# A change to a kernel

A Trainium2 kernel in raw Bass. Each change is traced through the code before it is run; then its result is given, and at the end why.

## The inputs

From the reference program:

~~~python
kernel_name = 'mk_macaron_d4_jaxref_r8_278f67'
~~~

The reference program's inputs, by name, type and shape:

~~~text
L0_attn_x: float32 [1, 2048, 128]
L0_attn_Wq: float32 [128, 1024]
L0_attn_Wk: float32 [128, 256]
L0_attn_Wv: float32 [128, 256]
L0_attn_Wconv: float32 [1536, 4]
L0_attn_Wa: float32 [128, 16]
L0_attn_Walpha: float32 [128, 16]
L0_attn_Wb: float32 [128, 4]
L0_attn_A_log: float32 [16]
L0_attn_dt_bias: float32 [16]
L0_attn_norm_w: float32 [64]
L0_attn_Wo: float32 [1024, 128]
L0_ffn_router_w: float32 [8, 128]
L0_ffn_router_b: float32 [8]
L0_ffn_expert_w: float32 [8, 128, 128]
L0_ffn_expert_b: float32 [8, 128]
L1_attn_W_in: float32 [128, 384]
L1_attn_b_in: float32 [384]
L1_attn_W_out: float32 [128, 128]
L1_attn_b_out: float32 [128]
L1_ffn_rw1: float32 [128, 128]
L1_ffn_rb1: float32 [128]
L1_ffn_rw2: float32 [128, 8]
L1_ffn_rb2: float32 [8]
L1_ffn_we1: float32 [8, 128, 512]
L1_ffn_be1: float32 [8, 512]
L1_ffn_we2: float32 [8, 512, 128]
L1_ffn_be2: float32 [8, 128]
L2_attn_guidance_trajectories: float32 [64, 128]
L2_ffn_router_gate: float32 [8, 128]
L2_ffn_w_gate: float32 [8, 512, 128]
L2_ffn_router_up: float32 [8, 128]
L2_ffn_w_up: float32 [8, 512, 128]
L2_ffn_router_down: float32 [8, 512]
L2_ffn_w_down: float32 [8, 128, 512]
L3_attn_a: float32 [128]
L3_attn_b: float32 [128]
L3_attn_w_out: float32 [128, 128]
L3_attn_b_out: float32 [128]
L3_ffn_router_w: float32 [128, 16]
L3_ffn_wg_r: float32 [16, 128, 32]
L3_ffn_wu_r: float32 [16, 128, 32]
L3_ffn_wd_r: float32 [16, 32, 128]
L3_ffn_wg_s: float32 [2, 128, 64]
L3_ffn_wu_s: float32 [2, 128, 64]
L3_ffn_wd_s: float32 [2, 64, 128]
~~~

## The kernel

This version passes the check below. Parts that the changes do not touch are left out, as marked.

~~~python
import numpy as np
import concourse.bass as bass
from concourse import mybir
from contextlib import ExitStack
F32 = mybir.dt.float32
BF16 = mybir.dt.bfloat16
ACT = mybir.ActivationFunctionType
ALU = mybir.AluOpType
AX = mybir.AxisListType
P = 128
D = 128
T = 2048
TB = 512
NB = T // TB
TPB = TB // P
# ... lines 16 to 20 left out
        self.sem, self.start = sem, LEAD
    def at(self, n):
        return n + (self.start + 1)
class Kit:
    def __init__(self, nc, stack):
        self.nc, self.stack = nc, stack
        self.counters = {n: Counter(stack.enter_context(nc.semaphore(n))) for n in COUNTERS}
# ... lines 28 to 33 stand in the diff
    def counter(self, name):
        return self.counters[name]
    def fresh(self, name):
        self.stage_tensors += 1
        return f"{name}_{self.stage_tensors}"
    def passed(self, counts):
        for name, n in counts.items():
            self.counters[name].start += n
class Carve:
    def __init__(self, region):
        self.region, self.used = region, 0
    def __call__(self, name, shape, dtype=F32):
        n = int(np.prod(shape[1:])) // (1 if dtype == F32 else 2)
# ... lines 47 to 54 left out
class Norm:
    def __init__(self, k, st, xn, left=0, apart=False, variance_bank=1, early=False):
        self.k, self.xn, self.left, self.early = k, xn, left, early
        self.bank1 = k.bank[variance_bank]
        self.square, self.sd = st("ln_square", [P, TB]), st("ln_sd", [P, P])
        self.apart = st("ln_apart", [P, TB]) if apart else None
        self.centred = k.counter("ln_centred")
        self.squared = k.counter("ln_squared")
        self.variance = k.counter("ln_variance")
        self.deviation = k.counter("ln_deviation")
# ... lines 65 to 68 left out
    def passed(self):
        if self.early:
            self.k.passed({"ln_copied": NB})
        self.k.passed({n: NB for n in ("ln_centred", "ln_squared", "ln_variance", "ln_deviation", "ln_inverted", "ln_spread",
                                       "ln_normed")})
    def here(self, n):
        return self.xn[:, bass.ds(n * TB + self.left, TB)]
    def pe_centre(self, pe, n):
        if self.early:
            pe.wait_ge(self.copied.sem, self.copied.at(n - 1))
        else:
            pe.wait_ge(self.normed.sem, self.normed.at(n - 1))
        pe.matmul(self.k.bank[0][:, :], self.k.centre[:, :], self.k.x[:, bass.ts(n, TB)],
                  start=True, stop=True).then_inc(self.centred.sem, 1)
    def act_square(self, act, n):
        act.wait_ge(self.centred.sem, self.centred.at(n))
        act.activation(self.square[:, :], self.k.bank[0][:, :], ACT.Square).then_inc(self.squared.sem, 1)
        copy = act.activation(self.here(n) if self.apart is None else self.apart[:, :], self.k.bank[0][:, :], ACT.Copy)
        if self.early:
            copy.then_inc(self.copied.sem, 1)
    def pe_variance(self, pe, n):
        if self.early:
            pe.wait_ge(self.normed.sem, self.normed.at(n - 1))
        pe.wait_ge(self.squared.sem, self.squared.at(n))
        for j in range(TPB):
            mm = pe.matmul(self.bank1[32 * j:32 * j + 32, 0:P], self.k.mean[:, 0:32], self.square[:, j * P:(j + 1) * P],
                           start=True, stop=True)
        mm.then_inc(self.variance.sem, 1)
    def act_deviation(self, act, n):
        act.wait_ge(self.variance.sem, self.variance.at(n))
        act.activation(self.sd[:, :], self.bank1[:, 0:P], ACT.Sqrt,
                       bias=self.k.ln_eps[:, :]).then_inc(self.deviation.sem, 1)
    def dve_invert(self, dve, n):
        dve.wait_ge(self.deviation.sem, self.deviation.at(n))
        dve.reciprocal(self.sd[:, :], self.sd[:, :]).then_inc(self.inverted.sem, 1)
    def pe_spread(self, pe, n):
        pe.wait_ge(self.inverted.sem, self.inverted.at(n))
        for j in range(TPB):
            mm = pe.matmul(self.bank1[:, j * P:(j + 1) * P], self.k.ident[:, 32 * j:32 * j + 1].to_broadcast([P, P]),
                           self.sd[:, :], start=True, stop=True)
        mm.then_inc(self.spread.sem, 1)
    def dve_norm(self, dve, n, scale=None):
        dve.wait_ge(self.spread.sem, self.spread.at(n))
        here = self.here(n) if self.apart is None else self.xn[:, :]
        centred = here if self.apart is None else self.apart[:, :]
        if scale is None:
            last = dve.tensor_tensor(here, self.bank1[:, :], centred, ALU.mult)
        else:
            last = dve.scalar_tensor_tensor(here, self.bank1[:, :], scale, centred, ALU.mult, ALU.mult)
        last.then_inc(self.normed.sem, 1)
class Route:
    def __init__(self, k, st, name, experts, routers, topk, denominator, rows, bias=None):
        self.k, self.E, self.R, self.topk, self.denominator, self.bias = k, experts, routers, topk, denominator, bias
        self.rows = rows
        W = self.W = experts * routers
        G = self.G = TPB * routers
# ... lines 125 to 127 left out
        self.shift = st(name + "_shift", [P, TPB, W])
        self.expo = st(name + "_expo", [P, TPB, W])
# ... lines 130 to 135 left out
        self.parts = k.parts[name]
# ... lines 137 to 139 left out
    def passed(self):
        self.k.passed({n: NB for n in self.names})
    def act_logits_out(self, act, n):
        act.wait_ge(self.logits.sem, self.logits.at(n))
        src = self.k.bank[1][0:self.W, :]
        if self.bias is None:
            act.activation(self.logT[0:self.W, :], src, ACT.Copy).then_inc(self.logits_out.sem, 1)
        else:
            act.activation(self.logT[0:self.W, :], src, ACT.Identity, bias=self.bias).then_inc(self.logits_out.sem, 1)
# ... lines 149 to 159 left out
    def dve_choose(self, dve, n):
        k, E, G, W, g = self.k, self.E, self.G, self.W, self.by_group
        over_e = lambda t: t.unsqueeze(2).to_broadcast([P, G, E])
        tok, shift, score, chosen, rest = map(g, (self.tok, self.shift, self.score, self.chosen, self.rest))
# ... lines 164 to 169 left out
        dve.tensor_tensor(shift, tok, over_e(self.top[:, :]), ALU.subtract).then_inc(self.shifted.sem, 1)
# ... lines 171 to 191 left out
    def dve_weigh(self, dve, n):
        E, G, W, g = self.E, self.G, self.W, self.by_group
        over_e = lambda t: t.unsqueeze(2).to_broadcast([P, G, E])
        expo, chosen, comb, rest = map(g, (self.expo, self.chosen, self.comb, self.rest))
        dve.drain()
        dve.wait_ge(self.exped.sem, self.exped.at(n))
# ... lines 198 to 204 left out
        total = self.sum[:, 1 if self.denominator == "all" else 0, :]
# ... lines 206 to 234 left out
    for step in range(steps):
        norm_step(0, step)
    for step in range(steps):
# ... lines 238 to 240 left out
        for step in range(steps):
# ... lines 242 to 254 left out
        def _(sp):
            for region, array in loads:
                sp.dma_start(region, array).then_inc(k.loaded, 16)
            k.loads += len(loads)
            sp.wait_ge(k.loaded, 16 * k.loads)
# ... lines 260 to 262 left out
        st = lambda name, shape, dt=F32: s.enter_context(nc.sbuf_tensor(k.fresh(name), shape, dt))
        xn = st("xn", [P, T])
        rows = k.rows
        scaled = st("scaled", [P, 2, TB])
        norm = Norm(k, st, xn, variance_bank=5)
        route = Route(k, st, "route", E, 1, 1, "all", rows, bias=w["router_b"])
        spread, scale, used = (k.counter(x) for x in ("spread", "scaled", "expert_used"))
        y_ready, x_done = k.counter("y_ready"), k.counter("x_done")
        bank_y = k.bank[4]
        block = s.enter_context(nc.Block())
# ... lines 273 to 350 left out
            def add_to_x(n):
                dve.wait_ge(y_ready.sem, y_ready.at(n))
                xb = k.x[:, bass.ts(n, TB)]
                dve.scalar_tensor_tensor(xb, bank_y[:, :], 0.5, xb, ALU.mult, ALU.add).then_inc(x_done.sem, 1)
# ... lines 355 to 361 left out
        st = lambda name, shape, dt=F32: s.enter_context(nc.sbuf_tensor(k.fresh(name), shape, dt))
        xn = st("xn", [P, T])
# ... lines 364 to 366 left out
        weight = st("weight", [P, 2, TB])
        weighted = st("weighted", [P, TB])
        norm = Norm(k, st, xn)
# ... lines 370 to 374 left out
        block = s.enter_context(nc.Block())
# ... lines 376 to 505 left out
        st = lambda name, shape, dt=F32: s.enter_context(nc.sbuf_tensor(k.fresh(name), shape, dt))
        xn = st("xn", [P, T])
# ... lines 508 to 512 left out
        weight = st("weight", [P, 2, TB])
        weighted = st("weighted", [P, TB])
        norm = Norm(k, st, xn)
        route = Route(k, st, "route", E, 2, 2, "chosen", rows)
        down_route = Route(k, st, "down_route", E, 1, 2, "chosen", down_rows)
        spread, scale = k.counter("spread"), k.counter("scaled")
        gate_ready, up_ready, gate_silu, inter_ready = (
            k.counter(x) for x in ("gate_ready", "up_ready", "gate_silu", "inter_ready"))
        down_spread, down_spread_out = k.counter("down_spread"), k.counter("down_spread_out")
        y_ready, x_done = k.counter("y_ready"), k.counter("x_done")
        block = s.enter_context(nc.Block())
# ... lines 524 to 746 left out
def shared_routed_ffn(k, w, loads=()):
    nc, E, C = k.nc, 16, 4
    with ExitStack() as s:
        st = lambda name, shape, dt=F32: s.enter_context(nc.sbuf_tensor(k.fresh(name), shape, dt))
        xn = st("xn", [P, T])
# ... lines 752 to 755 left out
        norm = Norm(k, st, xn, variance_bank=7)
# ... lines 757 to 763 left out
        block = s.enter_context(nc.Block())
# ... lines 765 to 835 left out
        def _(dve):
# ... lines 837 to 862 left out
            def add_to_x(n):
                dve.wait_ge(used.sem, used.at(n * C1 + C))
                xb = k.x[:, bass.ts(n, TB)]
                dve.scalar_tensor_tensor(xb, bank_y[:, :], 0.5, xb, ALU.mult, ALU.add).then_inc(x_done.sem, 1)
# ... lines 867 to 871 left out
def scan_attention(k, w):
    nc = k.nc
    with ExitStack() as s:
        st = Carve(k.big_upper)
# ... lines 876 to 878 left out
        norm = Norm(k, st, driven)
        tanh_done, scanned = k.counter("scan_input"), k.counter("scanned")
        y_ready, x_done = k.counter("y_ready"), k.counter("x_done")
        block = s.enter_context(nc.Block())
        @block.tensor
        def _(pe):
            def project(n):
                pe.wait_ge(scanned.sem, scanned.at(n))
                pe.wait_ge(x_done.sem, x_done.at(n - 1))
                pe.matmul(k.bank[2][:, :], w["w_out"], y[:, bass.ds(n * TB + 1, TB)],
                          start=True, stop=True).then_inc(y_ready.sem, 1)
# ... lines 890 to 899 left out
        def _(act):
            act.activation(decay[:, :], w["a"], ACT.Tanh).then_inc(tanh_done.sem, 1)
            act.preload_act_table_set("sqrt_and_others")
            with act.Fori(0, NB) as n:
                norm.act_square(act, n)
                norm.act_deviation(act, n)
        @block.vector
        def _(dve):
# ... lines 908 to 911 left out
            def scan(n):
                dve.drain()
                dve.tensor_tensor_scan(y[:, bass.ds(n * TB + 1, TB)], decay[:, 0:1].to_broadcast([P, TB]),
                                       driven[:, bass.ts(n, TB)], y[:, bass.ds(n * TB, 1)],
                                       ALU.mult, ALU.add).then_inc(scanned.sem, 1)
            def add_to_x(n):
                dve.wait_ge(y_ready.sem, y_ready.at(n))
                xb = k.x[:, bass.ts(n, TB)]
                dve.scalar_tensor_tensor(xb, k.bank[2][:, :], w["b_out"], xb, ALU.add,
                                         ALU.add).then_inc(x_done.sem, 1)
            with dve.Fori(0, NB - 1) as n:
                norm.dve_invert(dve, n + 1)
                scan(n)
                norm.dve_norm(dve, n + 1, scale=w["b"])
                add_to_x(n)
            scan(NB - 1)
            add_to_x(NB - 1)
# ... lines 929 to 1099 stand in the diff
    GROUPS, KT, QB = HEADS // GH, T // P, NB
    STEPS = GROUPS * QB
    SCALE = HD ** -0.5
    TILES_OF = KT * GH
    PAIRS_OF = 2 * GH * TPB
# ... lines 1105 to 1108 left out
    with ExitStack() as s:
        st = lambda name, shape, dt=F32: s.enter_context(nc.sbuf_tensor(k.fresh(name), shape, dt))
        xn = k.big_tail[:, 0:T]
# ... lines 1112 to 1120 left out
        early = Carve(k.probs[:, :])
        norm = Norm(k, early, xn, early=True)
        parts = early("qk_parts", [P, 2, 2, 3, TB], BF16)
        whole = k.big_low[:, 8192:8192 + 4 * TB].rearrange("p (a t) -> p a t", a=4)
        probs = k.probs[:, :].rearrange("p (b h t) -> p b h t", b=2, h=GH)
# ... lines 1126 to 1154 left out
        with nc.Block() as block:
            @block.sync
            def _(sp):
# ... lines 1158 to 1199 left out
                def spread_inverse(i):
# ... lines 1201 to 1205 left out
                    for h in range(GH):
                        sp.dma_start(by_sum[32 * h:32 * h + HD, :],
                                     inverse_rows[h:h + 1, :].to_broadcast([HD, TB])).then_inc(inverse_back.sem, 16)
# ... lines 1209 to 1235 left out
            def _(pool):
                def split_max(i):
# ... lines 1238 to 1240 left out
                    left = neg_max[:, :]
# ... lines 1242 to 1249 left out
                def values(g):
                    if g > 1:
                        pool.wait_ge(summed.sem, summed.at((g - 1) * QB * KT - 1))
                    bias = w["v_bias"][:, g * 32:(g + 1) * 32].rearrange("p (h d) -> p h d", d=HD)
                    for half in range(2):
                        at = slice(half * KT // 2, (half + 1) * KT // 2)
                        last = pool.tensor_tensor(v_group[g % 2][:, at, :, 0:HD],
                                                  v_all[half][:, :, g * 32:(g + 1) * 32].rearrange("p t (h d) -> p t h d", d=HD),
                                                  bias.unsqueeze(1).to_broadcast([P, KT // 2, GH, HD]), ALU.add)
                    last.then_inc(v_ready.sem, 1)
                def normalise(i):
                    pool.wait_ge(inverse_back.sem, dma(inverse_back, GH * (i + 1)))
                    pool.tensor_tensor(sums[:, i % 2, :], sums[:, i % 2, :], by_sum[:, :], ALU.mult).then_inc(normalised.sem, 1)
# ... lines 1263 to 1344 left out
                def project(i, before):
                    pe.wait_ge(normalised.sem, normalised.at(i))
                    pe.wait_ge(row_max.sem, row_max.at(before))
                    pe.matmul(k.bank[7][:, :], w["out"][:, i // QB * D:(i // QB + 1) * D], sums[:, i % 2, :],
                              start=True, stop=True).then_inc(y_ready.sem, 1)
# ... lines 1350 to 1476 left out
                def add_to_x(i):
                    dve.wait_ge(y_ready.sem, y_ready.at(i))
                    xb = k.x[:, i % QB * TB:(i % QB + 1) * TB]
                    if i // QB < GROUPS - 1:
                        last = dve.tensor_tensor(xb, k.bank[7][:, :], xb, ALU.add)
                    else:
                        last = dve.scalar_tensor_tensor(xb, k.bank[7][:, :], w["out_bias"], xb, ALU.add, ALU.add)
                    last.then_inc(x_done.sem, 1)
# ... lines 1485 to 1514 left out
CH = 128
# ... lines 1516 to 1526 left out
    st = Carve(k.big_high)
    xn = st("xn", [P, 3 + TB])
    norm = Norm(k, st, xn[:, 3:], apart=True)
# ... lines 1530 to 1546 left out
    table = k.gates
    made, copied, haloed, convolved, taps_ready = (
        k.counter(n) for n in ("gka_made", "gka_copied", "gka_haloed", "gka_convolved", "gka_taps_ready"))
# ... lines 1550 to 1762 left out
def run_chunks(k, w, scratch, by_head):
    nc = k.nc
    G, R, HD, PAIRS = 4, 4, 64, 2
    since_rows, step_rows = by_head
    st = Carve(k.big_high)
# ... lines 1768 to 1803 left out
    with nc.Block() as block:
# ... lines 1805 to 1911 left out
            def project(c):
                pe.wait_ge(oT_ready.sem, oT_ready.at(c * 2 + 1))
                for i in range(8):
                    mm = pe.matmul(k.bank[7][:, 0:CH], w["out"][:, i, :], oT[:, i, :], start=(i == 0), stop=(i == 7))
                mm.then_inc(y_ready.sem, 1)
# ... lines 1917 to 1948 left out
        def _(act):
# ... lines 1950 to 1966 left out
            def oT_copies(c):
                act.wait_ge(y_ready.sem, y_ready.at(c - 1))
                for p in range(PAIRS):
                    act.wait_ge(o_turned.sem, o_turned.at(c * 2 + p))
                    act.activation(flat(oT[:, 4 * p:4 * p + 4, :]), k.bank[7 - p][:, :], ACT.Copy,
                                   scale=w["norm_w"]).then_inc(oT_ready.sem, 1)
# ... lines 1973 to 1985 left out
        def _(pool):
# ... lines 1987 to 1997 left out
            def keys_until(c, b):
                pool.wait_ge(kv_ready.sem, kv_ready.at(c))
                pool.wait_ge(decay_made.sem, decay_made.at(c * G + (G - 1)))
# ... lines 2001 to 2033 left out
        def _(dve):
            def scan_decays(c, b, gs):
                dve.wait_ge(steps_here.sem, all_of(steps_here, c))
                dve.wait_ge(kd_ready.sem, kd_ready.at(c * 2 - 3))
                for g in gs:
                    dve.tensor_tensor_scan(flat(decay[b][:, g, :, :]), steps[b][:, g, :], flat(own_step[:, :, :]), 0.0,
                                           ALU.mult, ALU.add).then_inc(decay_made.sem, 1)
# ... lines 2041 to 2050 left out
            def next_x(c, b, u):
                for p in range(PAIRS):
                    dve.wait_ge(u_made.sem, u_made.at(c * 6 + (2 * u + p)))
                    dve.scalar_tensor_tensor(flat(x_new[:, p, :, :]), k.bank[4 + p][:, :], -0.25,
                                             flat(qkv[b][:, 4 * p:4 * p + 4, :]), ALU.mult, ALU.add).then_inc(x_ready.sem, 1)
            def keys_values(c, b, again=True):
# ... lines 2057 to 2061 left out
                for v, col in ((0, 20), (1, 16)):
                    for p in range(PAIRS):
                        last = dve.tensor_tensor(kv[b][:, p, v, :, :], cols[:, v, 2 * p:2 * p + 2, :],
                                                 gates[b][:, col + 2 * p:col + 2 * p + 2].unsqueeze(2).to_broadcast([P, 2, HD]),
                                                 ALU.mult)
                last.then_inc(kv_ready.sem, 1)
            def add_state(c, b):
                for p in range(PAIRS):
# ... lines 2070 to 2072 left out
                    add = k.bank[7 - p][:, :].rearrange("q (r v f) -> q r v f", r=R, v=2)
                    for half, rows in enumerate(halves):
                        dve.tensor_tensor(new[rows, :, half, :], add[rows, :, 0, :], new[rows, :, half, :], ALU.add)
                    dve.tensor_tensor(new[:, :, 2, :], add[:, :, 1, :], new[:, :, 2, :], ALU.add).then_inc(state_ready.sem, 1)
            def variance(c):
# ... lines 2078 to 2087 left out
                dve.tensor_scalar(o_var[:, :, :, :], o_var[:, :, :, :], 1e-6, None, ALU.add).then_inc(var_ready.sem, 1)
            def factor_of_o(c):
# ... lines 2090 to 2093 left out
                for p in range(PAIRS):
                    a = t["alpha"][:, :, 8 * p:8 * p + 8].rearrange("p c (h r) -> p r (c h)", h=2)
                    last = dve.tensor_tensor(o_var[:, p, :, :], o_var[:, p, :, :], a, ALU.mult)
                last.then_inc(factor_ready.sem, 1)
            def add_to_x(c):
                dve.wait_ge(y_ready.sem, y_ready.at(c))
                xb = k.x[:, bass.ts(c, CH)]
                dve.tensor_tensor(xb, k.bank[7][:, 0:CH], xb, ALU.add).then_inc(x_done.sem, 1)
# ... lines 2102 to 2129 left out
            def epilogue():
                variance(NCH - 1)
                factor_of_o(NCH - 1)
                add_to_x(NCH - 1)
            each_chunk(dve, prologue, chunk, epilogue)
    k.passed({"gka_loaded": 16 * NCH, "gka_steps_here": 16 * NCH, "gka_since_here": 32 * NCH, "gka_gates": NCH,
              "gka_decay_made": NCH * G, "gka_turned": NCH, "gka_kv": NCH, "gka_kd": (NCH - 1) * 2,
# ... lines 2137 to 2139 left out
              "gka_o_factor": NCH, "gka_o_scaled": NCH, "gka_o_turned": NCH * 2, "gka_oT": NCH * 2, "gka_y": NCH,
              "gka_x_done": NCH})
ROUTE_STEPS = ("logits", "logits_out", "by_token", "shifted", "exped", "weighed", "turned", "rows")
COUNTERS = (
    ["ln_centred", "ln_copied", "ln_squared", "ln_variance", "ln_deviation", "ln_inverted", "ln_spread", "ln_normed"]
# ... lines 2145 to 2153 stand in the diff
    + ["gka_" + x for x in (
        "made", "copied", "convolved", "kept_0", "kept_1", "kept_2", "kept_3", "silu", "k_squared", "haloed", "taps_ready",
        "z_made", "z_out", "sums_made", "sums_out", "act_step", "dve_step", "steps_turned", "rows_kept",
        "loaded", "steps_here", "since_here", "gates", "decay_made", "turned", "kv", "kd", "scores", "masked",
        "u", "x", "x_since", "x_used", "o_out", "state_decayed", "state_made", "state", "o_var", "o_sd", "o_factor",
        "o_scaled", "o_turned", "oT", "y", "x_done")]
)
# ... lines 2161 to 2166 stand in the diff
    t = lambda x, *axes: np.transpose(x, axes)
    f = np.float32
    eye = np.eye(P, dtype=f)
    def selector(width, groups, of):
        s = np.zeros((3 * width, groups, P), f)
        for part in range(3):
            for e in range(width):
                for grp in range(groups):
                    for m in range(P):
                        if of(grp, m) == e:
                            s[part * width + e, grp, m] = 1
        return np.concatenate([s.reshape(3 * width, groups * P), np.zeros((P - 3 * width, groups * P), f)], 0)
    out = {
        "const": {
            "centre": eye - f(1 / D), "mean": np.full((P, P), 1 / D, f), "ident": eye,
            "ln_eps": np.full((P, 1), LN_EPS, f),
            "descending8": np.tile(np.arange(8, 0, -1, dtype=f)[None], (P, 1)),
            "descending16": np.tile(np.arange(16, 0, -1, dtype=f)[None], (P, 1)),
# ... lines 2185 to 2219 left out
        "A0": {
# ... lines 2221 to 2224 left out
            "norm_w": np.tile(a["L0_attn_norm_w"], 2)[:, None],
            "A_log": np.tile(a["L0_attn_A_log"][None], (P, 1)), "dt_bias": np.tile(a["L0_attn_dt_bias"][None], (P, 1)),
            "one": np.ones((P, 1), f),
            "half": np.repeat(np.eye(2, dtype=f), 64, 0),
        },
        "conv_rows": {
            "taps": np.tile(t(conv_by_tile(a["L0_attn_Wconv"])[2::3], 0, 2, 1).reshape(1, -1), (P, 1)),
        },
        "A1": {
            "qk": a["L1_attn_W_in"][:, 0:256],
            "qk_bias": a["L1_attn_b_in"][0:256].reshape(2, P).T,
            "v": a["L1_attn_W_in"][:, 256:384],
            "v_bias": np.tile(a["L1_attn_b_in"][None, 256:384], (P, 1)),
            "out": np.concatenate([np.concatenate([a["L1_attn_W_out"].reshape(4, 4, 8, D), np.zeros((4, 4, 24, D), f)], 2)
                                   .reshape(4, P, D)[g] for g in range(4)], 1),
# ... lines 2240 to 2250 stand in the diff
def tile_features():
    return np.concatenate([np.arange(64) + 64 * (8 * p + 4 * half + r)
                           for p in range(2) for r in range(4) for half in range(2)])
def conv_by_tile(w):
    return w[np.concatenate([tile_features(), np.arange(1024, 1536)])].reshape(12, P, 4)
def packed(group):
    where, at = {}, 0
# ... lines 2258 to 2260 left out
    whole = np.zeros((P, at), np.float32)
# ... lines 2262 to 2271 left out
def build(nc, dram, where, x_in, x_out, stages=STAGES):
    with ExitStack() as stack:
# ... lines 2274 to 2276 left out
        first = k.sbuf("w_A0_or_L3_A3", [P, max(width["A0"], width["L3"] + width["A3"])])
        k.first = first
# ... lines 2279 to 2297 left out
        k.probs = k.sbuf("probs", [P, 8 * TB])
        k.x = k.sbuf("x", [P, T])
        k.centre, k.mean, k.ident, k.ln_eps = (piece("const", n) for n in ("centre", "mean", "ident", "ln_eps"))
# ... lines 2301 to 2310 left out
        k.parts = {n: k.sbuf(n + "_parts", [P, TPB, P], BF16) for n in k.logT}
# ... lines 2312 to 2318 left out
        with nc.Block() as block:
            @block.sync
            def _(sp):
                for region, array in ((k.x[:, :], x_in), *((resident[g][:, :], dram[g]) for g in ("const", "L0")),
                                      (select, dram["select"])):
                    sp.dma_start(region, array).then_inc(k.loaded, 16)
                for name in k.counters:
                    sp.sem_inc(k.counters[name].sem, LEAD)
                sp.wait_ge(k.loaded, 16 * k.loads)
            @block.gpsimd
            def _(pool):
                for t in (k.rows, k.down_rows, *k.logT.values()):
                    pool.memset(t[:, :], 0.0)
                for t in k.parts.values():
                    pool.memset(t[:, :, :], 0.0)
                pool.drain()
            @block.vector
            def _(dve):
                dve.wait_ge(k.loaded, 16 * k.loads)
                left = piece("L0", "expert_b")
                for part in range(3):
                    dve.tensor_copy(k.expert_b_parts[:, part, :], left)
                    dve.drain()
                    if part < 2:
                        dve.tensor_tensor(bias_rest[:, :], left, k.expert_b_parts[:, part, :], ALU.subtract)
                        dve.drain()
                        left = bias_rest[:, :]
# ... lines 2346 to 2387 left out
            def _(sp):
                sp.dma_start(x_out, k.x[:, :]).then_inc(stored, 16)
                sp.wait_ge(stored, 16)
# ... lines 2391 to 2402 left out
~~~

## The check

Each version is built for the chip and then run in the instruction-level simulator with its race detector on. The run must end, and the outputs must be finite and agree with the reference within bounds. A version can fail by a data race, a semaphore race, a deadlock, NaN or inf, wrong values, a read of memory that it has not written, or a refusal by the build. The simulator fills memory that was never written with NaN and refuses most reads of bytes that still belong to an earlier tile.

## Change 1, to the kernel above

~~~diff
--- before.py
+++ after.py
@@ -28,6 +28,7 @@
         self.stage_tensors = 0
         psum = stack.enter_context(nc.psum_tensor("psum", [P, 8 * TB], F32))
         self.bank = [psum[:, b * TB:(b + 1) * TB] for b in range(8)]
+        self.two_banks = [psum[:, b * TB:(b + 2) * TB] for b in (0, 2, 4, 6)]
         self.row_pair = [psum[:, b * TB:(b + 2) * TB] for b in (0, 6)]
     def sbuf(self, name, shape, dtype=F32):
         return self.stack.enter_context(self.nc.sbuf_tensor(name, shape, dtype))
@@ -929,171 +930,242 @@
     norm.passed()
     k.passed({"scan_input": 1, "scanned": NB, "y_ready": NB, "x_done": NB})
 def window_attention(k, w):
-    nc, G = k.nc, 64
-    H = WIN
+    nc, G, NT = k.nc, 64, T // P
+    V = P + G
     with ExitStack() as s:
         st = Carve(k.big_upper)
-        xn = st("xn", [P, T + 1])
-        diff = st("diff", [P, TB])
-        square = st("square", [P, TB])
-        size = st("size", [P, TB])
-        inv = st("inv", [P, TB])
-        unit = st("unit", [P, TB])
-        unit_size = st("unit_size", [P, TB])
-        direction = st("direction", [P, TB])
-        expo = st("expo", [P, TB])
-        total = st("total", [P, TB])
-        value = st("value", [P, H + T])
-        weight = st("weight", [P, H + T])
-        wsum = st("wsum", [P, TB])
-        early = st("early", [P, 2, WIN, WIN])
-        early_sum = st("early_sum", [P, 2, WIN])
-        gsq = st("gsq", [G, P])
-        gscale = st("gscale", [G, 1])
-        norm = Norm(k, Carve(k.probs), xn, left=1)
-        names = ("win_diff", "win_square", "win_sum", "win_size", "win_unit", "win_weight", "win_dir", "win_dots", "win_exp", "win_mix", "win_value", "win_out", "win_done")
-        (s_diff, s_square, s_sum, s_size, s_unit, s_weight, s_dir, s_dots, s_exp,
-         s_mix, s_value, s_out, s_done) = (k.counter(x) for x in names)
+        xn = st("xn", [P, NT, V])
+        parts = st("parts", [P, NT, V + 1])
+        mixed = st("mixed", [P, NT, V])
+        columns = lambda name: st(name, [P, NT])
+        var, rstd, mag_sq, mag, floor, inv, along, weight, blend, total = (columns(x) for x in (
+            "variance", "rstd", "mag_square", "mag", "mag_floor", "mag_inverse", "dot_scale", "own_scale", "guide_scale", "total"))
+        wsum = columns("weight_sum")
+        junk_st = Carve(k.probs)
+        junk = [junk_st(f"junk_{i}", [P, P]) for i in range(TPB)]
+        guide_turned = junk_st("guide_turned", [P, G])
+        guide_mean = junk_st("guide_mean", [G, 1])
+        guide_size = junk_st("guide_size", [G, 1])
+        guide_unit = junk_st("guide_unit", [G, P])
+        guided = junk_st("guided", [G, NB, TB])
+        names = ("win_guide_size", "win_guide_unit", "win_guide_turned", "win_guide_ready", "win_centred", "win_projected",
+                 "win_deviation", "win_xn", "win_diffed", "win_mag", "win_parts", "win_dot_scale", "win_weight", "win_exp",
+                 "win_values", "win_summed", "win_scaled", "win_mixed", "win_guided", "win_guided_out", "win_out", "win_done")
+        (guide_sized, guide_united, guide_turn, guide_ready, centred, projected, deviation, xn_ready, diffed, mag_ready,
+         parts_ready, scale_ready, weight_ready, exped, values_ready, summed, sum_ready, mixed_ready, guided_made, guided_out,
+         out_ready, done) = (k.counter(x) for x in names)
         block = s.enter_context(nc.Block())
-        @block.gpsimd
-        def _(pool):
-            pool.memset(xn[:, 0:1], 0.0)
-            pool.memset(value[:, 0:H], 0.0)
-            pool.memset(weight[:, 0:H], 0.0)
-            pool.memset(expo[:, :], 0.0)
-            pool.drain().then_inc(s_diff.sem, 1)
+        def two_banks(b, at=0):
+            return k.two_banks[at + b % 2].rearrange("p (t c) -> p t c", t=TPB)
+        def tile(b, t):
+            return b * TPB + t
+        def of(t, b):
+            return t[:, b * TPB:(b + 1) * TPB]
         @block.tensor
         def _(pe):
-            def body(n, nxt):
-                pe.wait_ge(s_square.sem, s_square.at(n))
-                pe.matmul(k.bank[2][:, :], w["ones"], square[:, :], start=True, stop=True).then_inc(s_sum.sem, 1)
-                pe.wait_ge(s_dir.sem, s_dir.at(n))
-                pe.matmul(k.bank[4][0:G, :], w["guideT"], direction[:, :], start=True, stop=True).then_inc(s_dots.sem, 1)
-                pe.wait_ge(s_exp.sem, s_exp.at(n + 1))
-                pe.matmul(k.bank[5][:, :], w["ones"], expo[:, :], start=True, stop=True)
-                pe.matmul(k.bank[6][:, :], w["guide"], expo[:, :], start=True, stop=True).then_inc(s_mix.sem, 1)
-                if nxt:
-                    norm.pe_centre(pe, n + 1)
-                    norm.pe_variance(pe, n + 1)
-                pe.wait_ge(s_value.sem, s_value.at(n))
-                for sh in range(WIN):
-                    mm = pe.matmul(k.bank[7][:, :], w["ramp"][:, sh * P:(sh + 1) * P],
-                                   value[:, bass.ds(n * TB + (H - sh), TB)],
-                                   start=(sh == 0), stop=(sh == WIN - 1))
-                mm.then_inc(s_out.sem, 1)
-                if nxt:
-                    norm.pe_spread(pe, n + 1)
-            norm.pe_centre(pe, 0)
-            norm.pe_variance(pe, 0)
-            norm.pe_spread(pe, 0)
-            with pe.Fori(0, NB - 1) as n:
-                body(n, True)
-            body(NB - 1, False)
+            def centre(b):
+                pe.wait_ge(xn_ready.sem, xn_ready.at(b - 2))
+                for t in range(TPB):
+                    mm = pe.matmul(two_banks(b)[:, t, 0:P], k.x[:, tile(b, t) * P:(tile(b, t) + 1) * P], k.centre[:, :],
+                                   start=True, stop=True)
+                mm.then_inc(centred.sem, 1)
+            def project(b):
+                if b == 0:
+                    pe.wait_ge(guide_ready.sem, guide_ready.at(0))
+                pe.wait_ge(deviation.sem, deviation.at(b))
+                for t in range(TPB):
+                    mm = pe.matmul(two_banks(b)[:, t, P:V], k.x[:, tile(b, t) * P:(tile(b, t) + 1) * P], guide_turned[:, :],
+                                   start=True, stop=True)
+                mm.then_inc(projected.sem, 1)
+            def differ(b):
+                pe.wait_ge(xn_ready.sem, xn_ready.at(b))
+                pe.wait_ge(parts_ready.sem, parts_ready.at(b - 2))
+                for t in range(TPB):
+                    i = tile(b, t)
+                    mm = pe.matmul(two_banks(b, 2)[:, t, 0:V], w["step"], xn[:, i, :], start=True, stop=(i == 0))
+                    if i > 0:
+                        mm = pe.matmul(two_banks(b, 2)[:, t, 0:V], w["step_over"], xn[:, i - 1, :], start=False, stop=True)
+                mm.then_inc(diffed.sem, 1)
+            def window_sums(b):
+                pe.wait_ge(values_ready.sem, values_ready.at(b))
+                if b > 1:
+                    pe.wait_ge(mixed_ready.sem, mixed_ready.at(b - 2))
+                for t in range(TPB):
+                    i = tile(b, t)
+                    mm = pe.matmul(two_banks(b)[:, t, 0:V + 1], w["band_first"] if i == 0 else w["band"], parts[:, i, :],
+                                   start=True, stop=(i == 0))
+                    if i > 0:
+                        mm = pe.matmul(two_banks(b)[:, t, 0:V + 1], w["band_over"], parts[:, i - 1, :], start=False, stop=True)
+                mm.then_inc(summed.sem, 1)
+            def turn(b):
+                pe.wait_ge(mixed_ready.sem, mixed_ready.at(b))
+                pe.wait_ge(guided_out.sem, guided_out.at(b - 2))
+                for t in range(TPB):
+                    mm = pe.matmul(k.bank[5 + b % 2 * 2][0:G, t * P:(t + 1) * P], mixed[:, tile(b, t), P:V], k.ident[:, :],
+                                   start=True, stop=True)
+                mm.then_inc(guided_made.sem, 1)
+            def add_up(b):
+                pe.wait_ge(guided_out.sem, guided_out.at(b))
+                pe.wait_ge(done.sem, done.at(b - 2))
+                pe.matmul(k.bank[4 + b % 2 * 2][:, :], w["guide_rows"], guided[:, b, :], start=True, stop=False)
+                for t in range(TPB):
+                    mm = pe.matmul(k.bank[4 + b % 2 * 2][:, t * P:(t + 1) * P], mixed[:, tile(b, t), 0:P], k.ident[:, :],
+                                   start=False, stop=(t == TPB - 1))
+                mm.then_inc(out_ready.sem, 1)
+            centre(0)
+            centre(1)
+            pe.wait_ge(guide_united.sem, guide_united.at(0))
+            pe.matmul(k.bank[4][:, 0:G], guide_unit[:, :], k.ident[0:G, 0:G], start=True, stop=True).then_inc(guide_turn.sem, 1)
+            project(0)
+            project(1)
+            for b in range(NB):
+                if b + 2 < NB:
+                    centre(b + 2)
+                differ(b)
+                if b + 2 < NB:
+                    project(b + 2)
+            pe.wait_ge(parts_ready.sem, parts_ready.at(NB - 1))
+            window_sums(0)
+            for b in range(NB):
+                if b + 1 < NB:
+                    window_sums(b + 1)
+                turn(b)
+                if b > 0:
+                    add_up(b - 1)
+            add_up(NB - 1)
         @block.scalar
         def _(act):
-            act.activation(gsq[:, :], w["guide_rows"], ACT.Square, accum_out=gscale[:, :])
+            act.activation(guide_unit[:, :], w["guide_rows"], ACT.Square, accum_out=guide_size[:, :])
             act.drain()
-            act.activation(gscale[:, :], gscale[:, :], ACT.Sqrt)
-            act.drain().then_inc(s_exp.sem, 1)
-            def body(n, nxt):
-                act.wait_ge(s_diff.sem, s_diff.at(n + 1))
-                act.activation(square[:, :], diff[:, :], ACT.Square).then_inc(s_square.sem, 1)
-                act.wait_ge(s_sum.sem, s_sum.at(n))
-                act.activation(size[:, :], k.bank[2][:, :], ACT.Sqrt).then_inc(s_size.sem, 1)
+            act.activation(guide_size[:, :], guide_size[:, :], ACT.Sqrt).then_inc(guide_sized.sem, 1)
+            def deviate(b):
+                act.wait_ge(centred.sem, centred.at(b))
+                for t in range(TPB):
+                    i = tile(b, t)
+                    act.activation(junk[t][:, :], two_banks(b)[:, t, 0:P], ACT.Square, accum_out=var[:, i:i + 1])
                 act.drain()
-                act.activation(weight[:, bass.ds(n * TB + H, TB)], size[:, :], ACT.Tanh, scale=2.0).then_inc(s_weight.sem, 1)
-                act.wait_ge(s_dots.sem, s_dots.at(n))
-                act.activation(expo[0:G, :], k.bank[4][0:G, :], ACT.Exp, scale=gscale[:, :]).then_inc(s_exp.sem, 1)
-                if nxt:
-                    norm.act_square(act, n + 1)
-                    norm.act_deviation(act, n + 1)
-            norm.act_square(act, 0)
-            norm.act_deviation(act, 0)
-            with act.Fori(0, NB - 1) as n:
-                body(n, True)
-            body(NB - 1, False)
+                act.activation(of(rstd, b), of(var, b), ACT.Sqrt, scale=1.0 / D, bias=k.ln_eps[:, :]).then_inc(deviation.sem, 1)
+            def magnitude(b):
+                act.wait_ge(parts_ready.sem, parts_ready.at(b))
+                for t in range(TPB):
+                    i = tile(b, t)
+                    act.activation(junk[t][:, :], parts[:, i, 0:P], ACT.Square, accum_out=mag_sq[:, i:i + 1])
+                act.drain()
+                act.activation(of(mag, b), of(mag_sq, b), ACT.Sqrt).then_inc(mag_ready.sem, 1)
+            def exponentials(b):
+                for t in range(TPB):
+                    i = tile(b, t)
+                    last = act.activation(parts[:, i, P:V], parts[:, i, P:V], ACT.Exp, scale=along[:, i:i + 1],
+                                          accum_out=total[:, i:i + 1])
+                last.then_inc(exped.sem, 1)
+            def mix(b):
+                act.wait_ge(sum_ready.sem, sum_ready.at(b))
+                for t in range(TPB):
+                    i = tile(b, t)
+                    last = act.activation(mixed[:, i, :], two_banks(b)[:, t, 0:V], ACT.Copy, scale=wsum[:, i:i + 1])
+                last.then_inc(mixed_ready.sem, 1)
+            def guide_out(b):
+                act.wait_ge(guided_made.sem, guided_made.at(b))
+                act.activation(guided[:, b, :], k.bank[5 + b % 2 * 2][0:G, :], ACT.Copy).then_inc(guided_out.sem, 1)
+            deviate(0)
+            deviate(1)
+            for b in range(NB):
+                if b + 2 < NB:
+                    deviate(b + 2)
+                magnitude(b)
+            act.drain()
+            act.activation(parts[:, :, V:V + 1].rearrange("p t o -> p (t o)"), mag[:, :], ACT.Tanh, scale=2.0).then_inc(weight_ready.sem, 1)
+            act.wait_ge(scale_ready.sem, scale_ready.at(0))
+            for b in range(NB):
+                exponentials(b)
+            mix(0)
+            for b in range(NB):
+                if b + 1 < NB:
+                    mix(b + 1)
+                guide_out(b)
         @block.vector
         def _(dve):
-            dve.wait_ge(s_exp.sem, s_exp.at(0))
-            dve.wait_ge(s_diff.sem, s_diff.at(0))
-            dve.tensor_scalar(gscale[:, :], gscale[:, :], 1e-8, None, ALU.max)
-            dve.drain()
-            dve.reciprocal(gscale[:, :], gscale[:, :])
-            dve.drain()
-            dve.tensor_scalar(gscale[:, :], gscale[:, :], 2.0, None, ALU.mult)
-            dve.drain()
-            def body(n, first, nxt):
-                here = bass.ds(n * TB + H, TB)
+            dve.tensor_reduce(guide_mean[:, :], w["guide_rows"], AX.X, ALU.add)
+            dve.drain()
+            dve.tensor_scalar(guide_mean[:, :], guide_mean[:, :], -1.0 / D, None, ALU.mult)
+            dve.wait_ge(guide_sized.sem, guide_sized.at(0))
+            dve.tensor_scalar(guide_size[:, :], guide_size[:, :], 1e-8, None, ALU.max)
+            dve.drain()
+            dve.reciprocal(guide_size[:, :], guide_size[:, :])
+            dve.drain()
+            dve.tensor_scalar(guide_size[:, :], guide_size[:, :], 2.0, None, ALU.mult)
+            dve.drain()
+            dve.tensor_scalar(guide_unit[:, :], w["guide_rows"], guide_mean[:, :], guide_size[:, :],
+                              ALU.add, ALU.mult).then_inc(guide_united.sem, 1)
+            def normalise(b):
+                dve.wait_ge(deviation.sem, deviation.at(b))
+                dve.reciprocal(of(rstd, b), of(rstd, b))
                 dve.drain()
-                dve.tensor_tensor(diff[:, :], xn[:, bass.ds(n * TB + 1, TB)], xn[:, bass.ds(n * TB, TB)],
-                                  ALU.subtract).then_inc(s_diff.sem, 1)
-                dve.wait_ge(s_size.sem, s_size.at(n))
-                dve.tensor_scalar(inv[:, :], size[:, :], 1e-6, None, ALU.max)
+                dve.wait_ge(projected.sem, projected.at(b))
+                for t in range(TPB):
+                    i = tile(b, t)
+                    last = dve.tensor_scalar(xn[:, i, :], two_banks(b)[:, t, 0:V], rstd[:, i:i + 1], None, ALU.mult)
+                last.then_inc(xn_ready.sem, 1)
+            def keep_parts(b):
+                dve.wait_ge(diffed.sem, diffed.at(b))
+                dve.tensor_copy(parts[:, b * TPB:(b + 1) * TPB, 0:V], two_banks(b, 2)[:, :, 0:V]).then_inc(parts_ready.sem, 1)
+            def values(b):
+                for t in range(TPB):
+                    i = tile(b, t)
+                    dve.tensor_scalar(parts[:, i, 0:P], parts[:, i, 0:P], weight[:, i:i + 1], None, ALU.mult)
+                dve.wait_ge(exped.sem, exped.at(b))
+                dve.reciprocal(of(total, b), of(total, b))
                 dve.drain()
-                dve.reciprocal(inv[:, :], inv[:, :])
+                dve.scalar_tensor_tensor(of(blend, b), of(total, b), 0.4, parts[:, b * TPB:(b + 1) * TPB, V], ALU.mult, ALU.mult)
                 dve.drain()
-                dve.scalar_tensor_tensor(inv[:, :], size[:, :], 1e-6, inv[:, :], ALU.is_gt, ALU.mult)
+                for t in range(TPB):
+                    i = tile(b, t)
+                    last = dve.tensor_scalar(parts[:, i, P:V], parts[:, i, P:V], blend[:, i:i + 1], None, ALU.mult)
+                last.then_inc(values_ready.sem, 1)
+            def invert_sums(b):
+                dve.wait_ge(summed.sem, summed.at(b))
+                dve.tensor_scalar(of(wsum, b), two_banks(b)[:, :, V], 1e-8, None, ALU.max)
                 dve.drain()
-                dve.tensor_tensor(unit[:, :], diff[:, :], inv[:, :], ALU.mult)
-                dve.tensor_tensor(unit_size[:, :], size[:, :], inv[:, :], ALU.mult)
-                dve.drain()
-                dve.tensor_scalar(unit_size[:, :], unit_size[:, :], 1e-8, None, ALU.max)
-                dve.drain()
-                dve.reciprocal(unit_size[:, :], unit_size[:, :])
-                dve.drain()
-                dve.tensor_tensor(direction[:, :], unit[:, :], unit_size[:, :], ALU.mult).then_inc(s_dir.sem, 1)
-                dve.wait_ge(s_weight.sem, s_weight.at(n))
-                dve.tensor_scalar(wsum[:, :], weight[:, here], float(ramp(WIN - 1, WIN)), None, ALU.mult)
-                for sh in range(1, WIN):
-                    dve.drain()
-                    dve.scalar_tensor_tensor(wsum[:, :], weight[:, bass.ds(n * TB + (H - sh), TB)],
-                                             float(ramp(WIN - 1 - sh, WIN)), wsum[:, :], ALU.mult, ALU.add)
-                dve.tensor_scalar(unit[:, :], unit[:, :], 0.6, None, ALU.mult)
-                dve.drain()
-                dve.wait_ge(s_mix.sem, s_mix.at(n))
-                dve.reciprocal(total[:, :], k.bank[5][:, :])
-                dve.drain()
-                dve.tensor_tensor(total[:, :], k.bank[6][:, :], total[:, :], ALU.mult)
-                dve.drain()
-                dve.scalar_tensor_tensor(total[:, :], total[:, :], 0.4, unit[:, :], ALU.mult, ALU.add)
-                dve.drain()
-                dve.tensor_tensor(value[:, here], total[:, :], weight[:, here], ALU.mult).then_inc(s_value.sem, 1)
-                dve.tensor_scalar(wsum[:, :], wsum[:, :], 1e-8, None, ALU.max)
-                dve.drain()
-                dve.reciprocal(wsum[:, :], wsum[:, :])
-                if nxt:
-                    norm.dve_invert(dve, n + 1)
-                dve.drain()
-                dve.wait_ge(s_out.sem, s_out.at(n))
-                dve.tensor_tensor(diff[:, :], k.bank[7][:, :], wsum[:, :], ALU.mult)
-                dve.drain()
-                if first:
-                    table = w["first"].rearrange("p (a b) -> p a b", b=WIN)
-                    for j, t in enumerate((value, weight)):
-                        dve.tensor_tensor(early[:, j, :, :], t[:, H:H + WIN].unsqueeze(1).to_broadcast([P, WIN, WIN]),
-                                          table, ALU.mult)
-                    dve.drain()
-                    dve.tensor_reduce(early_sum[:, :, :].rearrange("p j a -> p (j a)"),
-                                      early[:, :, :, :].rearrange("p j a b -> p (j a) b"), AX.X, ALU.add)
-                    dve.drain()
-                    dve.tensor_scalar(early_sum[:, 1, :], early_sum[:, 1, :], 1e-8, None, ALU.max)
-                    dve.drain()
-                    dve.reciprocal(early_sum[:, 1, :], early_sum[:, 1, :])
-                    dve.drain()
-                    dve.tensor_tensor(diff[:, 0:WIN], early_sum[:, 0, :], early_sum[:, 1, :], ALU.mult)
-                    dve.drain()
-                xb = k.x[:, bass.ts(n, TB)]
-                dve.tensor_tensor(xb, xb, diff[:, :], ALU.add).then_inc(s_done.sem, 1)
-                if nxt:
-                    norm.dve_norm(dve, n + 1)
-            norm.dve_invert(dve, 0)
-            norm.dve_norm(dve, 0)
-            body(0, True, True)
-            with dve.Fori(1, NB - 1) as n:
-                body(n, False, True)
-            body(NB - 1, False, False)
-    norm.passed()
-    k.passed({x: NB + (x in ("win_diff", "win_exp")) for x in names})
+                dve.reciprocal(of(wsum, b), of(wsum, b)).then_inc(sum_ready.sem, 1)
+            def add_to_x(b):
+                dve.wait_ge(out_ready.sem, out_ready.at(b))
+                xb = k.x[:, b * TB:(b + 1) * TB]
+                dve.tensor_tensor(xb, k.bank[4 + b % 2 * 2][:, :], xb, ALU.add).then_inc(done.sem, 1)
+            dve.wait_ge(guide_turn.sem, guide_turn.at(0))
+            dve.tensor_copy(guide_turned[:, :], k.bank[4][:, 0:G]).then_inc(guide_ready.sem, 1)
+            normalise(0)
+            normalise(1)
+            for b in range(NB):
+                keep_parts(b)
+                if b + 2 < NB:
+                    normalise(b + 2)
+            dve.wait_ge(mag_ready.sem, mag_ready.at(NB - 1))
+            dve.tensor_scalar(floor[:, :], mag[:, :], 1e-6, None, ALU.max)
+            dve.drain()
+            dve.reciprocal(floor[:, :], floor[:, :])
+            dve.drain()
+            dve.scalar_tensor_tensor(inv[:, :], mag[:, :], 1e-6, floor[:, :], ALU.is_gt, ALU.mult)
+            dve.drain()
+            dve.tensor_tensor(along[:, :], mag[:, :], inv[:, :], ALU.mult)
+            dve.drain()
+            dve.tensor_scalar(along[:, :], along[:, :], 1e-8, None, ALU.max)
+            dve.drain()
+            dve.reciprocal(along[:, :], along[:, :])
+            dve.drain()
+            dve.tensor_tensor(along[:, :], along[:, :], inv[:, :], ALU.mult).then_inc(scale_ready.sem, 1)
+            dve.wait_ge(weight_ready.sem, weight_ready.at(0))
+            dve.scalar_tensor_tensor(weight[:, :], inv[:, :], 0.6, parts[:, :, V], ALU.mult, ALU.mult)
+            dve.drain()
+            for b in range(NB):
+                values(b)
+                if b > 1:
+                    invert_sums(b - 2)
+            invert_sums(NB - 2)
+            invert_sums(NB - 1)
+            for b in range(NB):
+                add_to_x(b)
+    once = ("win_guide_size", "win_guide_unit", "win_guide_turned", "win_guide_ready", "win_dot_scale", "win_weight")
+    k.passed({x: 1 if x in once else NB for x in names})
 def softmax_attention(k, w, scratch):
     nc = k.nc
     HEADS, HD, GH = 16, 8, 4
@@ -2145,9 +2217,9 @@
     + [f"{r}_{x}" for r in ("route", "down_route", "wide_route") for x in ROUTE_STEPS]
     + ["spread", "spread_out", "scaled", "expert_used", "y_ready", "x_done", "router_pre", "router_hidden",
        "hidden_pre", "hidden_done", "gate_ready", "up_ready", "gate_silu", "inter_ready", "down_spread",
-       "down_spread_out", "scan_input", "scanned", "win_diff", "win_square", "win_sum", "win_size", "win_unit",
-       "win_weight", "win_dir", "win_dots", "win_exp", "win_mix", "win_value", "win_out",
-       "win_done", "qk_pre", "qk_out", "qk_split", "qk_kept_0", "qk_kept_1", "operands_loaded_0", "operands_loaded_1", "rows_loaded_0", "rows_loaded_1",
+       "down_spread_out", "scan_input", "scanned", "win_guide_size", "win_guide_unit", "win_guide_turned", "win_guide_ready", "win_centred",
+       "win_projected", "win_deviation", "win_xn", "win_diffed", "win_mag", "win_parts", "win_dot_scale", "win_weight", "win_exp",
+       "win_values", "win_summed", "win_scaled", "win_mixed", "win_guided", "win_guided_out", "win_out", "win_done", "qk_pre", "qk_out", "qk_split", "qk_kept_0", "qk_kept_1", "operands_loaded_0", "operands_loaded_1", "rows_loaded_0", "rows_loaded_1",
        "max_loaded", "sums_dealt", "sums_inverted", "inverse_back",
             "row_scores", "row_max", "max_split", "max_turned", "max_out", "scores", "exponentials", "summed",
             "sums_out", "normalised", "v_pre", "v_out", "v_ready", "ones_made", "inverse_kept", "neg_made"]
@@ -2161,6 +2233,8 @@
 WIN = 8
 def ramp(j, w):
     return 0.1 + 0.9 * j / (w - 1) if w > 1 else 0.1
+def band_weight(shift):
+    return ramp(WIN - 1 - shift, WIN) if 0 <= shift < WIN else 0.0
 def first_weight(p, m):
     return ramp(m - 1, p) if 1 <= m <= p else 0.0
 def pieces(**a):
@@ -2240,11 +2314,12 @@
             "out_bias": a["L1_attn_b_out"][:, None],
         },
         "A2": {
-            "guide": np.concatenate([a["L2_attn_guidance_trajectories"], np.zeros((P - 64, D), f)], 0),
-            "guide_rows": a["L2_attn_guidance_trajectories"], "guideT": a["L2_attn_guidance_trajectories"].T,
-            "ones": np.ones((P, P), f),
-            "ramp": np.concatenate([eye * f(ramp(WIN - 1 - s, WIN)) for s in range(WIN)], 1),
-            "first": np.tile(np.array([[first_weight(p, m) for m in range(WIN)] for p in range(WIN)], f).reshape(1, -1), (P, 1)),
+            "guide_rows": a["L2_attn_guidance_trajectories"],
+            "step": eye - np.eye(P, k=1, dtype=f), "step_over": -np.eye(P, k=1 - P, dtype=f),
+            "band": np.array([[band_weight(t - j) for t in range(P)] for j in range(P)], f),
+            "band_over": np.array([[band_weight(t + P - j) for t in range(P)] for j in range(P)], f),
+            "band_first": np.array([[first_weight(t, j) if t < WIN else band_weight(t - j) for t in range(P)]
+                                    for j in range(P)], f),
         },
     }
     return out
~~~

### Trace

1. Hunks in order.
- `Kit.__init__` gains `two_banks`, four views of 1024 fp32 columns: banks 0-1, 2-3, 4-5, 6-7.
- `window_attention` is rewritten token-major. SBUF: `xn`, `parts`, `mixed` and 11 column tiles in `k.big_upper`; `junk`, guide tiles and `guided` in `k.probs`. The gpsimd block and `Norm` go. There are 22 `win_*` counters.
- `COUNTERS` swaps 13 win names for 22.
- `band_weight` is added.
- Weights "A2" lose `guide`, `guideT`, `ones`, `ramp`, `first`, and gain `step`, `step_over`, `band`, `band_over`, `band_first`.

2. Space. In `big_upper`: 3072 + 3088 + 3072 + 11·16 = 9408 columns, against 2049 + 10·512 + 2·2056 + 128 + 16 + 128 + 1 = 11554 before. In `probs`: 512 + 64 + 1 + 1 + 128 + 2048 = 2754 of 4096. A2 is 128 + 5·128 = 768 columns, fewer than before. Space closes. Printed counters come to 8 + 24 + 69 + 45 = 146, below the 256 on the core, of which some are reserved.

3. PSUM layout. `rearrange("p (t c) -> p t c", t=TPB)` on 1024 columns gives c = 256, so two tiles per bank. The widest output in this view is 193 columns at offset 0 or 256, ending at 449 < 512. No matmul crosses a bank.

4. Guide prologue. ACT squares into `guide_unit` with `accum_out=guide_size`, drains, then Sqrt increments `guide_sized`. DVE reduces `guide_rows`, drains, scales `guide_mean`, waits `guide_sized`, and runs max, reciprocal and times 2 with drains between. It then overwrites `guide_unit`; ACT's scratch write is behind ACT's drain. `guide_mean` is finished by the drain after the max. PE waits `guide_united`, writes bank 4 columns 0:64; DVE copies it and increments `guide_ready`, which `project(0)` waits for. `differ(0)` reuses bank 4 only after that. Ordered.

5. Can the start-up waits be met? `xn_ready.at(-2)` is start - 1, `parts_ready.at(-2)` the same. Seeding adds LEAD to every counter, and the kernel's `kd_ready.at(c * 2 - 3)` reaches start - 2, so these are already satisfied.

6. Front half, banks 0-3. `centre(0)` writes 0-1, `centre(1)` writes 2-3. `deviate(b)` reads columns 0:P, drains, Sqrt increments `deviation`; `project(b)` waits it, so PE does not write a bank ACT is reading. `project` uses start=True in banks holding the centred columns: does that lose them? The Trainium skill's PSUM page says such a matmul clears bits over the bank, not data, and nothing accumulates there later. `normalise(b)` waits `deviation` and `projected`. `centre(2)` waits `xn_ready.at(0)`, which comes after both readers of banks 0-1. `centre(3)` likewise with batch 1.

7. Banks 4-7. `differ(b)` writes 4-5 or 6-7 after `xn_ready(b)` and `parts_ready(b-2)`. Each tile's group closes before the next tile's start, so the bit clear hits no open group. For tile 0 stop is on the first matmul; for tile 4 the previous tile 3 belongs to batch 0, already normalised.

8. Front-half cycle check.
- PE: c0, c1, guide, p0, p1, c2, d0, p2, c3, d1, p3, d2, d3.
- ACT: dev0, dev1, dev2, mag0, dev3, mag1, mag2, mag3.
- DVE: n0, n1, keep0, n2, keep1, n3, keep2, keep3.

p2 needs dev2, which needs c2, which needs n0. dev3 follows mag0, which needs keep0, which needs d0; all precede p3 on PE. n2 needs p2, and keep0 before it needs d0. d2 needs n2 and keep0. No cycle.

9. Algebra. `step[j,j+1] = -1` gives xn[t]-xn[t-1]; `step_over[127,0] = -1` carries the previous tile; token 0 subtracts zero, as the old memset column did. Subtracting each guide's mean before multiplying by raw x equals centring x. `along` is inv / max(mag·inv, 1e-8), the old direction factor; the factor 2/|guide| is already inside the projected columns. A zero difference gives along 0, exponentials 1, total 64: no NaN. `band_first` at t=0 is all zero, giving 0 over the 1e-8 floor as before; t=1..7 take `first_weight(t, j)`, t≥8 the band. These match the removed table.

10. Middle. After mag3 and a drain, Tanh fills `parts` column V from `mag`. `keep_parts` wrote only 0:V, so every column is written before PE's 193-column read. DVE waits `mag_ready.at(3)` before rewriting `mag`-derived columns, and reads column V only after `weight_ready`. ACT's exponentials rewrite P:V while DVE scales 0:P: disjoint columns. DVE touches P:V and `total` only after `exped.at(b)`. The inverse of `total`, `blend` and `weight` are each followed by a drain before they serve as inputs or scalars.

11. Back half. `window_sums(0)` reuses banks 0-1 after `normalise(2)`, since `differ(2)` already waited `xn_ready(2)`; banks 2-3 likewise with batch 3. For b=2 it waits `mixed_ready.at(0)`; `mix(0)` itself waited `sum_ready`, after DVE's read of column V, so both readers are done. `turn(b)` writes bank 5 or 7 after `guided_out(b-2)`; `add_up(b)` writes 4 or 6 after `done(b-2)`. The PE wait on `parts_ready.at(NB - 1)` covers the earlier readers of 4-7.

12. `add_up` opens the whole bank with the `guide_rows` product, then adds four slices with start=False. All columns carry set bits from the first matmul, so all four accumulate. No other group opens in bank 4 or 6 between.

13. Back-half cycle check.
- PE: w0, w1, t0, w2, t1, a0, w3, t2, a1, t3, a2, a3.
- ACT: mix0, mix1, g0, mix2, g1, mix3, g2, g3.
- DVE: v0, v1, v2, inv0, v3, inv1, inv2, inv3, x0..x3.

w2 needs v2 and mix0; inv0 follows v2 and needs only w0. a0 needs g0, after mix1, needing inv1 and w1. w3 needs v3 and mix1. a2 needs g2, after mix3, which needs w3, and done(0), behind inv3, which also needs only w3. It runs to the end.

14. Counts. Six names increment once; the other sixteen increment NB times, matching `k.passed`. ln counters are neither incremented nor passed here. `k.x` is overwritten after all `projected` waits.

15. Operand legality. DVE takes at most one PSUM tensor in each instruction; `add_to_x` pairs bank with SBUF. ACT Copy with an AP scale appears in `oT_copies`. One doubt remains: `parts[:, :, V:V+1].rearrange("p t o -> p (t o)")` merges a step-193 dimension with one of size 1. As an access pattern it is a plain stride of 193; whether the builder accepts the merge, the Trainium skill does not say. The body of `Carve` is left out too, though it served 2-D to 4-D shapes and G-row tiles before.

16. Weighing. No fault was found. The riskiest new access is `window_sums(b + 1)` reusing bank pairs read by two engines, closed by `pe.wait_ge(mixed_ready.sem, mixed_ready.at(b - 2))` together with `act.wait_ge(sum_ready.sem, sum_ready.at(b))`. The residual risk is a build refusal at the size-1 merge. The forecast is a pass.

Verdict before the run: it passes the check (chance of passing: 84 in 100).

### Result

The version passed the check. It also gave the right result on a Trainium2 chip.

## Why change 1 passed

A near version failed with a data race:

~~~text
PsumBankConflict: PSUM bank conflict (core 0): PE WRITE(psum) and the earlier Activation READ(psum) both use PSUM bank 0, partitions 0-31, and nothing orders them: the earlier instruction is Activation instruction #1874 and engine PE is only synchronized with Activation instructions through #1872.
Prior Instruction I-18250 : ACT Activation out=[dt.float32@probs_set+128:[[4096, 128], [1, 128]], dt.float32@big_set+21733:[[24576, 128], [1, 1]]] in=[dt.float32@psum_set+256:[[4096, 128], [1, 128]], 0, 1, 0] func=ActivationFunctionType.Square 
[cut]
~~~

From that version to this one (the hunks that bear on the fault; 5 others are left out):

~~~diff
--- before.py
+++ after.py
@@ -973,4 +973,5 @@
                 if b == 0:
                     pe.wait_ge(guide_ready.sem, guide_ready.at(0))
+                pe.wait_ge(deviation.sem, deviation.at(b))
                 for t in range(TPB):
                     mm = pe.matmul(two_banks(b)[:, t, P:V], k.x[:, tile(b, t) * P:(tile(b, t) + 1) * P], guide_turned[:, :],
~~~

The easiest place to break is bank reuse in the front half. `project(b)` writes columns P:V of the same `two_banks(b)` whose columns 0:P ACT squares in `deviate(b)`. The columns are disjoint, the banks are not. The PSUM page states the rule: TensorE and ScalarE may not access one bank and 32-partition quadrant at once, whatever the addresses. The line that keeps it is `pe.wait_ge(deviation.sem, deviation.at(b))`: the increment sits on the Sqrt after `act.drain()`, behind all four reads.

The near version lacked that line. The message names an Activation Square reading 128 columns at `psum_set+256`, in bank 0. That fits `two_banks(b)[:, t, 0:P]` with t = 1 and an even b. PE was synchronized with Activation only through #1872, and the read is #1874. The PE instruction is not named. It is likely `project(0)`: `centre(2)` waits `xn_ready.at(0)`, whose DVE chain already waited `deviation`, and for `project(2)` all of `deviate(1)` would lie between that wait's tie to ACT and the read, more than the gap from #1872 to #1874.

Elsewhere in this version, ACT squares `parts` in SBUF for the magnitude, leaving DVE's copy as the only reader of the differences in banks 4 to 7. `mix` waits `sum_ready` after DVE's read of column V. `add_up` opens its output bank once per batch.

The trace in hindsight. Step 6 decided it: "`project(b)` waits it, so PE does not write a bank ACT is reading" is the edge missing from the near version. Step 16 ranked `window_sums` as riskiest instead, though its closing lines hold.

One false detail in step 6: "nothing accumulates there later". `window_sums` adds a `start=False` product in banks 0 to 3; it is harmless, since its own `start=True` product comes first.

The space sums, the 146 printed counters and the engine orders recount as stated. Step 15 rested on a guess about the size-1 rearrange and on `Carve`, most of whose `__call__` is left out; the pass settles that the build takes both here.

To carry over. When a change packs a matmul's output beside columns that another engine still reads, check order per PSUM bank and quadrant rather than per column, and look for a wait by PE on that reader's completion.
